# A change to a kernel

A Trainium2 kernel in raw Bass. Each change is traced through the code before it is run; then its result is given, and at the end why.

## The inputs

From the reference program:

~~~python
kernel_name = 'mk_seq_postln_d1_jaxref_r8_e1e9b4'
~~~

The reference program's inputs, by name, type and shape:

~~~text
L0_attn_hidden_states: float32 [4, 1024, 256]
L0_attn_wq: float32 [256, 256]
L0_attn_wk: float32 [256, 64]
L0_attn_wv: float32 [256, 64]
L0_attn_wo: float32 [256, 256]
L0_ffn_gate_w: int32 [1024, 256]
L0_ffn_gate_scale: float32 [1024]
L0_ffn_up_w: int32 [1024, 256]
L0_ffn_up_scale: float32 [1024]
L0_ffn_down_w: int32 [256, 1024]
L0_ffn_down_scale: float32 [256]
~~~

## The kernel

This version passes the check below. Parts that the changes do not touch are left out, as marked.

~~~python
from contextlib import ExitStack
import concourse.bass as bass
from concourse import mybir
B, S, E = 4, 1024, 256
T = B * S
H, HKV, D = 16, 4, 16
G = H // HKV
I = 1024
ZERO_POINT = 128.0
EPS = 1e-5
P = 128
CH = 512
KE = E // P
KI = I // P
HALF = D // 2
PAIRS = B * HKV // 2
UNITS = 2
QH = S // CH
KT = S // P
COMBOS = 3
GROUPS = 2
GROUP = P // GROUPS
ROWS = COMBOS * D
Q_LOADS = 16 * GROUPS * 2
K_LOADS = 16 * GROUPS * 2
SHIFT = 2
SHIFTS = 16 * GROUPS * SHIFT
QT = CH // P
MAXES = G * QT * QH
RING = MAXES + 1
BANKS = 3
LEAD = 12
# ... lines 33 to 46 stand in the diff
f32r = mybir.dt.float32r
i32 = mybir.dt.int32
ALU = mybir.AluOpType
ACT = mybir.ActivationFunctionType
AX = mybir.AxisListType
def layer(nc, x, xT, wq, wkv, wo, gate_w, gate_scale, up_w, up_scale, down_w, down_scale,
          cos, sin_q, cos_k, sin_k, identity, out):
    ctx = ExitStack()
    with ctx:
        def sb(name, shape, dt=fp32, scope=ctx):
            return scope.enter_context(nc.sbuf_tensor(name, shape, dt))
        def sem(name):
            return ctx.enter_context(nc.semaphore(name))
        q_parts = nc.dram_tensor("q_parts", (B * H, 2, D, S), fp32).ap()
        k_parts = nc.dram_tensor("k_parts", (B, 2 * D, HKV, S + CH), fp32).ap()
        sums_d = nc.dram_tensor("sums_d", (UNITS * G, S), fp32).ap()
        inv_d = nc.dram_tensor("inv_d", (UNITS * G, S), fp32).ap()
        v_all = sb("v_all", [P, B * HKV, KT, 2 * D])
        attn = sb("attn", [P, PAIRS, S])
        wo_sb = sb("wo_sb", [P, KE, E])
        wo_h, wo_l = sb("wo_h", [P, KE, E], f32r), sb("wo_l", [P, KE, E], f32r)
        ident = sb("ident", [P, P])
        gate_s, up_s = sb("gate_s", [P, KI]), sb("up_s", [P, KI])
        down_s = sb("down_s", [P, E])
# ... lines 71 to 88 stand in the diff
        down_h, down_l = sb("down_h", [P, KI, E], f32r), sb("down_l", [P, KI, E], f32r)
        sums = sb("sums", [P, PER])
        inv_sums = sb("inv_sums", [P, PER])
        inv_rows = sb("inv_rows", [P, S])
# ... lines 93 to 105 left out
        above = [sb(f"above{c}", [P, CH], fp32, two) for c in range(2)]
        k_max = [sb(f"k_max{s}", [P, S + CH], f32r, two) for s in range(UNITS)]
# ... lines 108 to 129 left out
        y = [v_all[:, TT * c:TT * (c + 1)].rearrange("p u t d -> p u (t d)") for c in range(2)]
        three.close()
        pair_bank = [ctx.enter_context(nc.psum_tensor(f"pair_bank{c}", [P, 2, CH], fp32)) for c in range(2)]
        ring_bank = [ctx.enter_context(nc.psum_tensor(f"ring_bank{c}", [P, CH], fp32)) for c in range(BANKS)]
        pv_bank = ctx.enter_context(nc.psum_tensor("pv_bank", [P, CH], fp32))
# ... lines 135 to 149 stand in the diff
        kv_loaded = [sem(f"kv_loaded{s}") for s in range(UNITS)]
        shift_loaded = [sem(f"shift_loaded{k}") for k in range(HALVES)]
        scores_ready, probs_ready, pv_done = sem("scores_ready"), sem("probs_ready"), sem("pv_done")
        above_ready = sem("above_ready")
        ring_ready, ring_used, row_max_ready = sem("ring_ready"), sem("ring_used"), sem("row_max_ready")
        shift_h_ready = sem("shift_h_ready")
        pv_copied = sem("pv_copied")
        attn_stored = [sem(f"attn_stored{c}") for c in range(QH)]
        sums_loaded, inv_ready, inv_stored, inv_loaded, norm_done = (sem(n) for n in ("sums_loaded", "inv_ready", "inv_stored", "inv_loaded", "norm_done"))
# ... lines 159 to 178 left out
        def blocks(half, t):
            return [(r, (2 if paired(half, t, r) else 0) if i == 0 else 1) for i in range(2) for r in range(GROUPS)]
        readers, places = [], {}
        def place(key, reader):
            places[key] = len(readers)
            readers.append(reader)
        def step(i):
            half, t = divmod(i // 2, KT)
# ... lines 187 to 192 stand in the diff
            where = early[(n, h) if n < BLOCKS else (BLOCKS, HOOKS - 1)]
# ... lines 194 to 205 stand in the diff
            return (half, t) if half < HALVES * PAIRS else None
        def split_at(g):
            n, t = divmod(g, KT)
            return n + 1 if t == SPLIT_AT and n + 1 < HALVES * PAIRS else None
        for g in range(HALVES * PAIRS * KT):
            for e in range(4):
                if e == 1 and split_at(g) is not None:
                    place((split_at(g), "split"), "max")
# ... lines 214 to 220 stand in the diff
        def taken_through(key):
            return ring_used, readers[:places[key] + 1].count("max")
# ... lines 223 to 229 left out
        def bank_of(key):
            return ring_banks[bank_index(places[key])]
# ... lines 232 to 234 left out
        for (half, e), pos in places.items():
            if readers[pos] == "above":
# ... lines 237 to 244 stand in the diff
        def load_q(pair, k, queue):
            s, qh = k // QH, k % QH
            for r in range(GROUPS):
                head = (UNITS * pair + s) * G + 2 * r
                src = q_parts[head:head + 2, :, :, qh * CH:(qh + 1) * CH]
                row = r * GROUP
                queue.dma_start(q_sb[k][row:row + 2 * D].bitcast(fp32), src.rearrange("j c r t -> (c r) j t")).then_inc(q_loaded[k], 16)
                queue.dma_start(q_sb[k][row + 2 * D:row + ROWS].bitcast(fp32), src[:, 0].rearrange("j r t -> r j t")).then_inc(q_loaded[k], 16)
        def load_k(dst, pair, s, done, queue):
            width = S + CH if dst is k_max else S
            for r in range(GROUPS):
                head = UNITS * pair + s
                src = k_parts[head // HKV, :, head % HKV, 0:width]
                row = r * GROUP
                queue.dma_start(dst[s][row + D:row + ROWS].bitcast(fp32), src).then_inc(done[s], 16)
                queue.dma_start(dst[s][row:row + D].bitcast(fp32), src[0:D]).then_inc(done[s], 16)
        block = ctx.enter_context(nc.Block())
        @block.sync
        def _(sp):
            def load_kv(pair, s):
# ... lines 265 to 278 stand in the diff
                sp.wait_ge(*split)
                for r in range(GROUPS):
                    heads = G // GROUPS * QT
                    for o in range(SHIFT):
                        row = r * GROUP + ROWS + o
# ... lines 284 to 328 stand in the diff
                sp.dma_start(dst[:], src).then_inc(weights_loaded, 16)
            def store_pv(pair, k):
                s, qh = k // QH, k % QH
                cols = slice(qh * CH, (qh + 1) * CH)
                sp.wait_ge(pv_copied, HALVES * pair + k + 1)
                for j in range(G):
                    rows = slice(s * 64 + j * D, s * 64 + (j + 1) * D)
                    sp.dma_start(attn[rows, pair, cols], pv_sb[qh][32 * j:32 * j + D, :]).then_inc(attn_stored[qh], 16)
# ... lines 337 to 341 left out
            def spread_inverses(pair):
# ... lines 343 to 345 left out
                sp.dma_start(inv_d.rearrange("h (i u) -> (h i) u", u=PER), inv_sums[:]).then_inc(inv_stored, 16)
                sp.wait_ge(inv_stored, 16 * pair + 16)
# ... lines 348 to 355 stand in the diff
                for k in range(HALVES):
                    n = HALVES * p + k
                    if not (first and k == 0):
                        if not last or k == 0:
# ... lines 360 to 416 left out
            for c in range(2):
                sp.wait_ge(out_stored[c], 16 * (B + c))
        @block.gpsimd
        def _(pool):
            pool.memset(v_all[:, :, :, D:2 * D], 1.0).then_inc(memsets, 1)
            pool.memset(neg_half[:], -0.5).then_inc(memsets, 1)
            pool.wait_ge(memsets, 2)
            for s in range(UNITS):
# ... lines 425 to 477 stand in the diff
                flat_h, flat_l = (t[:].rearrange("p k n -> p (k n)") for t in (w_h, w_l))
                rows = w.shape[0] // 2
                for half in range(2):
                    i = 2 * n + half
                    cols = slice(half * I, (half + 1) * I)
# ... lines 483 to 498 left out
            def normalize_last(c):
                pool.wait_ge(attn_stored[c], 2 * STORES * PAIRS)
                pool.wait_ge(inv_loaded, 16 * UNITS * G * PAIRS)
                part = attn[:, PAIRS - 1, c * CH:(c + 1) * CH]
# ... lines 503 to 555 left out
            def tail_rsqrt(h):
                part = slice(2 * h, 2 * h + 2)
                pool.wait_ge(tail_eps[h], 2)
                pool.tensor_tensor(rstd2[:, part], var_eps2[:, part], neg_half[:, part], ALU.pow).then_inc(tail_rstd[h], 1)
                pool.wait_ge(tail_rstd[h], 1)
                pool.tensor_tensor(offset2[:, part], minus_mean2[:, part], rstd2[:, part], ALU.mult).then_inc(tail_offset[h], 1)
            tail_add(2 * B - 1, 1)
            pool.wait_ge(y_ready, TT * (2 * B - 1))
            for h in range(2):
# ... lines 565 to 606 stand in the diff
            def take_max(half, e):
                t = e // 4
                r, kind = blocks(half, t)[e % 4]
                if kind == 2:
                    return
                bank = entry((half, e))
                qt, i = max_pair(t)
                col = ((GROUPS * r + i) * QT + qt) * QH + kind
                if paired(half, t, r):
                    sem_above, count = taken(places[half, e - GROUPS])
                    dve.wait_ge(sem_above, count)
                    buf = above[(count - 1) % 2]
# ... lines 619 to 622 left out
            def row_maxima(half):
                dve.wait_ge(*taken_through((half, MAXES - 1)))
                dve.tensor_reduce(row_max[half % 2][:], block_max[half % 2][:].rearrange("p (r k) -> p r k", k=QH), AX.X, ALU.max).then_inc(row_max_ready, 1)
            def split_shift(bank, half, index, guard):
                if guard is not None:
                    dve.wait_ge(*guard)
                dve.tensor_copy(shift[half % 2][:, 0, :], bank[0:G * QT, 0:P]).then_inc(shift_h_ready, 1)
                dve.wait_ge(shift_h_ready, index + 1)
                dve.tensor_tensor(shift[half % 2][:, 1, :], bank[0:G * QT, 0:P], shift[half % 2][:, 0, :].bitcast(fp32), ALU.subtract).then_inc(ring_used, 1)
            def early_maxima(n, h):
# ... lines 633 to 638 stand in the diff
                        continue
                    take_max(half, e)
# ... lines 641 to 658 stand in the diff
            for h in range(HOOKS):
                early_maxima(BLOCKS, h)
            def maxima(g):
                for e in range(4):
                    if e == 1 and split_at(g) is not None:
                        half = split_at(g)
                        guard = None if half < 2 else (shift_loaded[(half - 2) % HALVES], SHIFTS * ((half - 2) // HALVES + 1))
# ... lines 666 to 775 left out
            def tail_moments(h):
# ... lines 777 to 783 left out
                part = slice(2 * h, 2 * h + 2)
# ... lines 785 to 788 left out
                dve.tensor_scalar(var_eps2[:, part], mean_var2[:, part, 1], EPS, None, ALU.add).then_inc(tail_eps[h], 1)
            dve.wait_ge(scaled, TT * 2 * B)
            dve.tensor_tensor(y[1][:, 0:2, :], y[1][:, 0:2, :], x1[1][:, 0:2, :], ALU.add).then_inc(tail_sum[0], 1)
# ... lines 792 to 794 left out
            dve.tensor_scalar(y[1][:, TT - 1, :], y[1][:, TT - 1, :], rstd2[:, TT - 1:TT], offset2[:, TT - 1:TT], ALU.mult, ALU.add).then_inc(tail_last, 1)
        @block.scalar
# ... lines 797 to 828 stand in the diff
                    if kind == 2:
                        key = (half, 4 * t + e)
                        act.wait_ge(ring_ready, places[key] + 1)
                        count = taken(places[key])[1]
                        if count > 2:
                            act.wait_ge(*last_reader[count - 2])
                        act.activation(above[(count - 1) % 2][:], bank_of(key), ACT.Relu).then_inc(above_ready, 1)
            def early_takes(n, h, first=0, last=None):
# ... lines 837 to 867 stand in the diff
                    act.activation(x1T_h[c][:, k, :], ring_bank[k][:], ACT.Copy).then_inc(x1T_h_ready, 1)
            def copy_pv(n, k, guard):
                act.wait_ge(pv_done, 8 * n + 8)
                if guard is not None:
                    act.wait_ge(*guard)
                act.activation(pv_sb[k % QH][:], pv_bank[:], ACT.Copy).then_inc(pv_copied, 1)
            def attention(p, first, last):
                for k in range(HALVES):
                    n = HALVES * p + k
                    for t in range(KT):
# ... lines 878 to 885 left out
                        if t == 0 and not (first and k == 0):
                            prev = (k - 1) % HALVES
                            guard = None if first and k < 3 else (attn_stored[prev % QH], 2 * STORES * p + (STORES * ((k - 1) // QH) if k else -STORES))
# ... lines 889 to 923 left out
            each(B, ffn)
            hid_high(2 * B * KI - 1, KI - 1)
            norm2_apply(2 * B - 2, 0)
            for t in range(TT - 1):
                act.wait_ge(tail_offset[t // 2], 1)
# ... lines 929 to 942 stand in the diff
                k, t = half % HALVES, e // 4
                qt, i = max_pair(t)
                r, kind = blocks(half, t)[e % 4]
                rows = slice(r * GROUP, r * GROUP + ROWS)
                pe.matmul(bank, q_sb[k][rows, i, qt * P:(qt + 1) * P], k_max[k // QH][rows, kind * CH:(kind + 1) * CH],
                          start=True, stop=True).then_inc(ring_ready, 1)
            def max_loaded(half):
                k = half % HALVES
                pe.wait_ge(q_loaded[k], Q_LOADS * (half // HALVES + 1))
                if k % QH == 0:
                    pe.wait_ge(kmax_loaded[k // QH], K_LOADS * (half // HALVES + 1))
            def transpose_max(half):
                pe.wait_ge(row_max_ready, half + 1)
# ... lines 956 to 962 stand in the diff
                ins.then_inc(ring_ready, 1)
            def early_work(n, h):
                for key in early[n, h]:
# ... lines 966 to 971 stand in the diff
                        if key[1] == 0:
                            max_loaded(key[0])
                        max_block(*key)
            def project_q(m, j, k):
# ... lines 976 to 993 stand in the diff
                    j, k = divmod(h, KE)
                    if j < 2:
# ... lines 996 to 998 left out
                    if m or h:
                        early_work(*divmod(HOOKS * m + h - 1, HOOKS))
# ... lines 1001 to 1007 stand in the diff
                head = 2 * (n // HALVES) + k // QH
                if t == 0 and not first_use:
                    pe.wait_ge(pv_copied, n)
                for j in range(G):
                    ins = pe.matmul(pv_bank[32 * j:32 * j + 2 * D, :], v_all[:, head, t, :], probs[t % 2][:, 2 * (j % 2) + j // 2, :],
                                    start=(t == 0), stop=(t == KT - 1))
                ins.then_inc(pv_done, 1)
            def project_part(m, c, h, first, count):
                terms = [(t, v, w, k) for t in (0, 1) for v, w in ((attn_h, wo_h), (attn_l, wo_h), (attn_h, wo_l)) for k in range(KE)]
                for q in range(first, first + count):
                    t, v, w, k = terms[q]
                    ins = pe.matmul(ring_bank[h][:, t * E:(t + 1) * E], v[c][:, k, (2 * h + t) * P:(2 * h + t + 1) * P], w[:, k, :],
# ... lines 1020 to 1161 left out
def rope_tables(np):
    inv = (1.0 / np.float32(10000.0) ** (np.arange(0, D, 2, dtype=np.float32) / np.float32(D))).astype(np.float32)
    angle = np.arange(S, dtype=np.float32)[:, None] * inv[None, :]
    return np.cos(angle).T.astype(np.float32), np.sin(angle).T.astype(np.float32)
def kernel(**inputs):
    import numpy as np
    import concourse.bacc as bacc
    from concourse.bass_utils import run_bass_kernel_spmd
# ... lines 1170 to 1183 stand in the diff
        "up_w": a["L0_ffn_up_w"].T,
        "up_scale": a["L0_ffn_up_scale"].reshape(KI, P).T,
        "down_w": a["L0_ffn_down_w"].T,
# ... lines 1187 to 1194 stand in the diff
    nc = bacc.Bacc("TRN2", target_bir_lowering=False, num_devices=1)
    args = [nc.dram_tensor(n, v.shape, mybir.dt.from_np(v.dtype), kind="ExternalInput").ap() for n, v in arrays.items()]
    out = nc.dram_tensor("out", (T, E), fp32, kind="ExternalOutput").ap()
# ... lines 1198 to 1200 left out
~~~

## The check

Each version is built for the chip and then run in the instruction-level simulator with its race detector on. The run must end, and the outputs must be finite and agree with the reference within bounds. A version can fail by a data race, a semaphore race, a deadlock, NaN or inf, wrong values, a read of memory that it has not written, or a refusal by the build. The simulator fills memory that was never written with NaN and refuses most reads of bytes that still belong to an earlier tile.

## Change 1, to the kernel above

~~~diff
--- before.py
+++ after.py
@@ -33,14 +33,15 @@
 SPLIT_AT = 5
 FIRST = 5
 HOOKS = 6
-GAPS = 2
 BLOCKS = 2 * B
 MIXED = (0, 2, 4, 6)
 PER = UNITS * G * S // P
 HALVES = UNITS * QH
 STORES = 16 * (G + 1)
-QK = 3
-PARTS = (3, 4, 7)
+Q_PARTS = 4
+K_PARTS = 3
+STRIP = HKV * HALF
+K_STORES = 2
 LAG = 2
 TT = CH // P
 fp32 = mybir.dt.float32
@@ -71,18 +72,20 @@
         neg_half = sb("neg_half", [P, TT])
         one = ExitStack()
         x_in = [attn[:, m, :].rearrange("p (k c) -> p k c", k=KE) for m in range(BLOCKS)]
-        wq_sb, wkv_sb = sb("wq_sb", [P, KE, E], fp32, one), sb("wkv_sb", [P, KE, 3 * HKV * D], fp32, one)
+        wq_sb, wkv_sb = sb("wq_sb", [P, KE, E], fp32, one), sb("wkv_sb", [P, KE, 2 * HKV * D], fp32, one)
         cos_sb, sinq_sb = sb("cos_sb", [P, S], fp32, one), sb("sinq_sb", [P, S], fp32, one)
         cosk_sb, sink_sb = sb("cosk_sb", [P, CH], fp32, one), sb("sink_sb", [P, CH], fp32, one)
-        by_cos = [sb(f"by_cos{c}", [P, CH], fp32, one) for c in range(QK)]
-        by_sin = [sb(f"by_sin{c}", [P, CH], fp32, one) for c in range(QK)]
+        by_cos = [sb(f"by_cos{c}", [P, CH], fp32, one) for c in range(3)]
+        by_sin = [sb(f"by_sin{c}", [P, CH], fp32, one) for c in range(3)]
         v_rows = [sb(f"v_rows{c}", [P, CH], fp32, one) for c in range(2)]
-        rotated = [sb(f"rotated{c}", [P, CH], fp32, one) for c in range(QK)]
-        rotated_k = [rotated[QK - 1], sb("rotated_k1", [P, CH], fp32, one)]
-        gap = sb("gap", [HKV * D, CH], fp32, one)
+        rotated = [sb(f"rotated{c}", [P, CH], fp32, one) for c in range(2)]
+        rotated_k = sb("rotated_k", [P, CH], fp32, one)
+        key_signs = sb("key_signs", [P, 2, STRIP], fp32, one)
         gap_h, gap_l = sb("gap_h", [HKV * D, CH], f32r, one), sb("gap_l", [HKV * D, CH], f32r, one)
-        high = [sb(f"high{c}", [P, CH], f32r, one) for c in range(2 * QK)]
-        low = [sb(f"low{c}", [P, CH], f32r, one) for c in range(2 * QK)]
+        high = [sb(f"high{c}", [P, CH], f32r, one) for c in range(4)]
+        low = [sb(f"low{c}", [P, CH], f32r, one) for c in range(4)]
+        high_k = [sb(f"high_k{c}", [P, CH], f32r, one) for c in range(2)]
+        low_k = [sb(f"low_k{c}", [P, CH], f32r, one) for c in range(2)]
         one.close()
         gate_h, gate_l = sb("gate_h", [P, KE, I], f32r), sb("gate_l", [P, KE, I], f32r)
         up_h, up_l = sb("up_h", [P, KE, I], f32r), sb("up_l", [P, KE, I], f32r)
@@ -135,15 +138,17 @@
         sum_bank = [pv_bank, ring_bank[2]]
         q_bank = [pair_bank[0][:, 0, :], pair_bank[0][:, 1, :], pair_bank[1][:, 0, :]]
         ring_banks = [ring_bank[0][:], ring_bank[1][:], pair_bank[1][:, 1, :]] + q_bank + [ring_bank[2][:]]
-        kv_bank = [ring_bank[2], pv_bank]
-        proj_loaded, consts_loaded = sem("proj_loaded"), sem("consts_loaded")
+        k_bank, v_bank = ring_bank[2], pv_bank
+        wq_loaded, wkv_loaded, k_tables_loaded = sem("wq_loaded"), sem("wkv_loaded"), sem("k_tables_loaded")
+        q_tables_loaded = [sem(f"q_tables_loaded{c}") for c in range(2)]
         weights_loaded, ident_loaded = sem("weights_loaded"), sem("ident_loaded")
         x_loaded = [sem(f"x_loaded{m}") for m in range(BLOCKS)]
         proj_ready, v_used, v_rows_ready = sem("proj_ready"), sem("v_used"), sem("v_rows_ready")
         parts_ready, rot_ready, hi_ready = sem("parts_ready"), sem("rot_ready"), sem("hi_ready")
-        lo_ready = [sem(f"lo_ready{j}") for j in range(QK)]
-        stored = [sem(f"stored{c}") for c in range(2 * QK)]
-        gap_ready, gap_h_ready, gap_l_ready, gap_stored = (sem(n) for n in ("gap_ready", "gap_h_ready", "gap_l_ready", "gap_stored"))
+        lo_ready = [sem(f"lo_ready{j}") for j in range(2)]
+        stored = [sem(f"stored{c}") for c in range(4)]
+        k_parts_ready, k_rot_ready, k_hi_ready, k_lo_ready, k_stored = (sem(n) for n in ("k_parts_ready", "k_rot_ready", "k_hi_ready", "k_lo_ready", "k_stored"))
+        signs_ready, gap_h_ready, gap_l_ready, gap_stored = (sem(n) for n in ("signs_ready", "gap_h_ready", "gap_l_ready", "gap_stored"))
         memsets, cleared = sem("memsets"), sem("cleared")
         q_loaded = [sem(f"q_loaded{k}") for k in range(HALVES)]
         kmax_loaded = [sem(f"kmax_loaded{s}") for s in range(UNITS)]
@@ -187,6 +192,8 @@
             return [(half, 4 * t + 2 * (i % 2) + r) for r in range(GROUPS)]
         early = {(n, h): [] for n in range(BLOCKS + 1) for h in range(HOOKS)}
         for b in range(B):
+            if b < B - 1:
+                early[2 * b + 2, HOOKS - 2].append(("gap", b))
             early[min(2 * b + 3, BLOCKS), 1].append(("v", b))
         for i in range(2 * LEAD):
             n, h = divmod(FIRST * HOOKS + i, HOOKS)
@@ -194,12 +201,13 @@
             if i == 2 * KT + 1:
                 where.append((0, "split"))
             where.extend(step(i))
+        early[BLOCKS, HOOKS - 1].append(("gap", B - 1))
         for n in range(BLOCKS + 1):
             if n == BLOCKS:
                 wide_from = len(readers)
             for h in range(HOOKS):
                 for key in early[n, h]:
-                    place(key, "v" if key[0] == "v" else "max" if key[1] == "split" else ("above" if blocks(key[0], key[1] // 4)[key[1] % 4][1] == 2 else "max"))
+                    place(key, key[0] if key[0] in ("v", "gap") else "max" if key[1] == "split" else ("above" if blocks(key[0], key[1] // 4)[key[1] % 4][1] == 2 else "max"))
         early_entries = len(readers)
         def maxima_at(g):
             half, t = divmod(g + LEAD, KT)
@@ -214,7 +222,7 @@
                 if maxima_at(g):
                     half, t = maxima_at(g)
                     place((half, 4 * t + e), "above" if blocks(half, t)[e][1] == 2 else "max")
-        ring_taken = {"max": (ring_used, 1), "above": (above_ready, 1), "v": (v_used, 2)}
+        ring_taken = {"max": (ring_used, 1), "above": (above_ready, 1), "v": (v_used, 2), "gap": (gap_l_ready, 1)}
         def taken(pos):
             done, each_time = ring_taken[readers[pos]]
             return done, each_time * readers[:pos + 1].count(readers[pos])
@@ -237,8 +245,6 @@
                 last_reader[taken(pos)[1]] = taken(places[half, e + GROUPS])
         def max_pair(t):
             return t % QT, t // QT
-        def stores(slot):
-            return 16 * 2
         def each(n, body):
             for i in range(n):
                 body(i, i == 0, i == n - 1)
@@ -265,14 +271,18 @@
                 load_k(k_sb, pair, s, kv_loaded, sp)
             def load_x(m):
                 sp.dma_start(x_in[m], xT_v[:, :, m * CH:(m + 1) * CH]).then_inc(x_loaded[m], 16)
+            def load_q_tables(c):
+                cols = slice(c * CH, (c + 1) * CH)
+                for dst, src in ((cos_sb, cos), (sinq_sb, sin_q)):
+                    sp.dma_start(dst[:, cols], src[:, cols]).then_inc(q_tables_loaded[c], 16)
+            sp.dma_start(wq_sb[:], wq.rearrange("(k p) n -> p k n", p=P)).then_inc(wq_loaded, 16)
             load_x(0)
-            for dst, src in ((wq_sb, wq), (wkv_sb, wkv)):
-                sp.dma_start(dst[:], src.rearrange("(k p) n -> p k n", p=P)).then_inc(proj_loaded, 16)
-            for dst, src in ((cos_sb, cos), (sinq_sb, sin_q)):
-                sp.dma_start(dst[:], src).then_inc(consts_loaded, 16)
+            load_q_tables(0)
+            sp.dma_start(wkv_sb[:], wkv.rearrange("(k p) n -> p k n", p=P)).then_inc(wkv_loaded, 16)
+            for dst, src in ((cosk_sb, cos_k), (sink_sb, sin_k)):
+                sp.dma_start(dst[:], src).then_inc(k_tables_loaded, 16)
             load_x(1)
-            for dst, src in ((cosk_sb, cos_k), (sink_sb, sin_k)):
-                sp.dma_start(dst[:], src).then_inc(consts_loaded, 16)
+            load_q_tables(1)
             load_x(2)
             sp.dma_start(ident[:], identity).then_inc(ident_loaded, 16)
             def load_shift(pair, k, split):
@@ -284,45 +294,53 @@
                         dst = q_sb[k][row:row + 1].rearrange("o j (q p) -> o (j q) p", p=P)
                         sp.dma_start(dst.bitcast(fp32), shift[k % 2][r * heads:(r + 1) * heads, o, :].bitcast(fp32)).then_inc(shift_loaded[k], 16)
             def first_loads():
-                for slot in range(2 * QK):
-                    sp.wait_ge(stored[slot], stores(slot))
+                for slot in range(4):
+                    sp.wait_ge(stored[slot], 16 * 2)
+                sp.wait_ge(k_stored, 16 * 2 * K_STORES)
                 sp.wait_ge(gap_stored, 16 * 2)
                 sp.wait_ge(memsets, 6)
                 load_k(k_max, 0, 0, kmax_loaded, sp)
                 load_q(0, 0, sp)
-            def projections(b, first, last):
-                for c in range(2):
-                    cols = slice(c * CH, (c + 1) * CH)
-                    for j in range(QK):
-                        if j == 2 and c == 0 and not first:
-                            store_gap(b - 1)
-                        if j == 1 and 2 < 2 * b + c + 2 < BLOCKS:
-                            load_x(2 * b + c + 2)
-                        if b == 3 and c == 0 and j == 1:
-                            load_kv(0, 0)
-                            load_k(k_max, 0, 1, kmax_loaded, sp)
-                            load_q(0, QH, sp)
-                        if b == 1 and c == 1 and j == 1:
-                            first_loads()
-                        if b == 2 and c == 0 and j == 2:
-                            load_q(0, 1, sp)
-                        if last and c == 1 and j == 1:
-                            load_shift(0, 0, taken_through((0, "split")))
-                        slot = QK * c + j
-                        for part, buf, ready, count in ((0, high, hi_ready, 2 * QK * b + slot + 1), (1, low, lo_ready[j], 2 * b + c + 1)):
-                            sp.wait_ge(ready, count)
-                            if j < 2:
-                                dst = q_parts[H * b:H * (b + 1), part, j * HALF:(j + 1) * HALF, cols]
-                                sp.dma_start(dst, buf[slot][:].bitcast(fp32)).then_inc(stored[slot], 16)
-                            else:
-                                store_k(part, b, cols, buf[slot], stored[slot])
-            def store_k(part, b, cols, buf, done):
-                dst = k_parts[b, part * D:(part + 1) * D, :, cols].rearrange("r h t -> (r h) t")
-                sp.dma_start(dst, buf[0:HKV * D, :].bitcast(fp32)).then_inc(done, 16)
+            def store_q(m, j):
+                b, c = divmod(m, 2)
+                slot = 2 * c + j
+                cols = slice(c * CH, (c + 1) * CH)
+                for part, buf, ready, count in ((0, high, hi_ready, 2 * m + j + 1), (1, low, lo_ready[j], m + 1)):
+                    sp.wait_ge(ready, count)
+                    dst = q_parts[H * b:H * (b + 1), part, j * HALF:(j + 1) * HALF, cols]
+                    sp.dma_start(dst, buf[slot][:].bitcast(fp32)).then_inc(stored[slot], 16)
+            def store_k(b):
+                for part, buf, ready in ((0, high_k, k_hi_ready), (1, low_k, k_lo_ready)):
+                    sp.wait_ge(ready, b + 1)
+                    for a in range(2):
+                        dst = k_parts[b, part * D + a * HALF:part * D + (a + 1) * HALF, :, 0:S].rearrange("r h (c t) -> c (r h) t", c=2)
+                        sp.dma_start(dst, buf[b % 2][a * 2 * STRIP:(a + 1) * 2 * STRIP, :].bitcast(fp32)).then_inc(k_stored, 16)
             def store_gap(b):
                 for part, buf, ready in ((0, gap_h, gap_h_ready), (1, gap_l, gap_l_ready)):
                     sp.wait_ge(ready, b + 1)
-                    store_k(part, b, slice(S, S + CH), buf, gap_stored)
+                    dst = k_parts[b, part * D:(part + 1) * D, :, S:S + CH].rearrange("r h t -> (r h) t")
+                    sp.dma_start(dst, buf[:].bitcast(fp32)).then_inc(gap_stored, 16)
+            def projections(b, first, last):
+                for c in range(2):
+                    m = 2 * b + c
+                    if last and c == 0:
+                        load_kv(0, 0)
+                        load_k(k_max, 0, 1, kmax_loaded, sp)
+                        load_q(0, QH, sp)
+                    store_q(m, 0)
+                    if m + 3 < BLOCKS:
+                        load_x(m + 3)
+                    if m == 3:
+                        first_loads()
+                    if last and c == 1:
+                        load_shift(0, 0, taken_through((0, "split")))
+                    store_q(m, 1)
+                    if c == 0 and not first:
+                        store_gap(b - 1)
+                    if m == 4:
+                        load_q(0, 1, sp)
+                    if c == 1:
+                        store_k(b)
             each(B, projections)
             for dst, src in ((wo_sb, wo.rearrange("(k p) n -> p k n", p=P)), (gate_s, gate_scale),
                              (up_s, up_scale), (down_s, down_scale)):
@@ -348,8 +366,9 @@
                 for h in range(UNITS * G):
                     sp.dma_start(inv_rows[h * D:(h + 1) * D, :], inv_d[h:h + 1].broadcast_to([D, S])).then_inc(inv_loaded, 16)
             store_gap(B - 1)
-            for slot in range(2 * QK):
-                sp.wait_ge(stored[slot], stores(slot) * B)
+            for slot in range(4):
+                sp.wait_ge(stored[slot], 16 * 2 * B)
+            sp.wait_ge(k_stored, 16 * 2 * K_STORES * B)
             sp.wait_ge(gap_stored, 16 * 2 * B)
             sp.wait_ge(v_used, 2 * B)
             def attention(p, first, last):
@@ -425,53 +444,44 @@
                 for r in range(GROUPS):
                     pool.memset(k_sb[s][r * GROUP + GROUP // 2:(r + 1) * GROUP].bitcast(fp32), -1.0).then_inc(memsets, 1)
             pool.wait_ge(memsets, 6)
-            def low_part(n, slot, j, guard):
-                rows = P if j < 2 else HKV * D
-                if guard is not None:
-                    pool.wait_ge(*guard)
-                pool.wait_ge(hi_ready, n + 1)
-                src = rotated[j] if j < 2 else rotated_k[slot // QK]
-                pool.tensor_tensor(low[slot][0:rows], src[0:rows], high[slot][0:rows].bitcast(fp32), ALU.subtract).then_inc(lo_ready[j], 1)
             def rotate(m, j):
-                b, c = divmod(m, 2)
-                rows = P if j < 2 else HKV * D
-                pool.wait_ge(parts_ready, PARTS[-1] * m + PARTS[j])
+                pool.wait_ge(parts_ready, Q_PARTS * m + 3 + j)
                 if m:
-                    pool.wait_ge(lo_ready[j], m if j < 2 else m - 1)
-                if j == QK - 1 and b:
-                    pool.wait_ge(gap_ready, b)
-                dst = rotated[j] if j < 2 else rotated_k[c]
-                pool.tensor_tensor(dst[0:rows], by_cos[j][0:rows], by_sin[j][0:rows], ALU.add if j else ALU.subtract).then_inc(rot_ready, 1)
+                    pool.wait_ge(lo_ready[j], m)
+                pool.tensor_tensor(rotated[j][:], by_cos[j][:], by_sin[j][:], ALU.add if j else ALU.subtract).then_inc(rot_ready, 1)
             def low_of(m, j):
                 b, c = divmod(m, 2)
-                slot = QK * c + j
-                low_part(QK * m + j, slot, j, (stored[slot], stores(slot) * b) if b else None)
-            def key_gap(b):
-                pool.wait_ge(rot_ready, 2 * QK * (b + 1))
-                pool.wait_ge(gap_stored, 16 * 2 * b)
-                pool.tensor_tensor(gap[:], rotated_k[0][0:HKV * D], rotated_k[1][0:HKV * D], ALU.subtract).then_inc(gap_ready, 1)
-            def gap_low(b):
-                pool.wait_ge(gap_h_ready, b + 1)
-                pool.tensor_tensor(gap_l[:], gap[:], gap_h[:].bitcast(fp32), ALU.subtract).then_inc(gap_l_ready, 1)
+                slot = 2 * c + j
+                if b:
+                    pool.wait_ge(stored[slot], 16 * 2 * b)
+                pool.wait_ge(hi_ready, 2 * m + j + 1)
+                pool.tensor_tensor(low[slot][:], rotated[j][:], high[slot][:].bitcast(fp32), ALU.subtract).then_inc(lo_ready[j], 1)
+            def rotate_k(b):
+                pool.wait_ge(k_parts_ready, K_PARTS * (b + 1))
+                if b:
+                    pool.wait_ge(k_lo_ready, b)
+                    pool.wait_ge(ring_ready, places["gap", b - 1] + 1)
+                pool.tensor_tensor(rotated_k[:], by_cos[2][:], by_sin[2][:], ALU.add).then_inc(k_rot_ready, 1)
+            def low_of_k(b):
+                if b > 1:
+                    pool.wait_ge(k_stored, 16 * 2 * K_STORES * (b - 1))
+                pool.wait_ge(k_hi_ready, b + 1)
+                pool.tensor_tensor(low_k[b % 2][:], rotated_k[:], high_k[b % 2][:].bitcast(fp32), ALU.subtract).then_inc(k_lo_ready, 1)
             for m in range(BLOCKS):
                 b, c = divmod(m, 2)
                 rotate(m, 0)
-                if m:
-                    low_of(m - 1, 2)
-                if c == 0 and b > GAPS:
-                    key_gap(b - 1)
+                if c == 0 and b:
+                    low_of_k(b - 1)
                 rotate(m, 1)
                 if m >= FIRST:
                     low_of(m, 0)
                 low_of(m, 1)
-                if c == 0 and b > GAPS:
-                    gap_low(b - 1)
-                rotate(m, 2)
-            low_of(BLOCKS - 1, 2)
-            key_gap(B - 1)
-            gap_low(B - 1)
-            for slot in range(2 * QK):
-                pool.wait_ge(stored[slot], stores(slot) * B)
+                if c == 1:
+                    rotate_k(b)
+            low_of_k(B - 1)
+            for slot in range(4):
+                pool.wait_ge(stored[slot], 16 * 2 * B)
+            pool.wait_ge(k_stored, 16 * 2 * K_STORES * B)
             pool.wait_ge(gap_stored, 16 * 2 * B)
             pool.wait_ge(v_used, 2 * B)
             for n, (w, w_h, w_l) in enumerate(((gate_w, gate_h, gate_l), (up_w, up_h, up_l), (down_w, down_h, down_l))):
@@ -565,42 +575,42 @@
                 tail_rsqrt(h)
         @block.vector
         def _(dve):
-            dve.wait_ge(consts_loaded, 16 * 4)
             for c in range(2):
                 dve.memset(block_max[c][:], -3.0e38).then_inc(cleared, 1)
             dve.wait_ge(cleared, 2)
             def rotary_q(m, j):
                 cols = slice((m % 2) * CH, (m % 2 + 1) * CH)
                 dve.wait_ge(proj_ready, 3 * m + j + 1)
+                if m < 2 and j == 0:
+                    dve.wait_ge(q_tables_loaded[m], 16 * 2)
                 if m and j == 0:
-                    dve.wait_ge(rot_ready, QK * (m - 1) + 2)
+                    dve.wait_ge(rot_ready, 2 * m)
                 src = q_bank[(2 * m + j) % 3]
                 products = [(by_cos[j], cos_sb), (by_sin[1 - j], sinq_sb)]
                 for dst, table in products if j == 0 else products[::-1]:
                     dve.tensor_tensor(dst[:], src, table[:, cols], ALU.mult).then_inc(parts_ready, 1)
-            def rotary_k(m):
-                at, rows, mid = HKV * D * (m % 2), HKV * D, HKV * HALF
-                dve.wait_ge(proj_ready, 3 * m + 3)
-                k_bank = kv_bank[m % 2]
-                if m:
-                    dve.wait_ge(rot_ready, QK * m)
-                dve.tensor_tensor(by_cos[2][0:rows], k_bank[at:at + rows, :], cosk_sb[at:at + rows, :], ALU.mult).then_inc(parts_ready, 1)
-                dve.tensor_tensor(by_sin[2][0:mid], k_bank[at + mid:at + rows, :], sink_sb[at + mid:at + rows, :], ALU.mult).then_inc(parts_ready, 1)
-                dve.tensor_tensor(by_sin[2][mid:rows], k_bank[at:at + mid, :], sink_sb[at:at + mid, :], ALU.mult).then_inc(parts_ready, 1)
+            def rotary_k(b):
+                half = P // 2
+                dve.wait_ge(proj_ready, 3 * (2 * b + 1) + 3)
+                if b == 0:
+                    dve.wait_ge(k_tables_loaded, 16 * 2)
+                else:
+                    dve.wait_ge(k_rot_ready, b)
+                dve.tensor_tensor(by_cos[2][:], k_bank[:], cosk_sb[:], ALU.mult).then_inc(k_parts_ready, 1)
+                dve.tensor_tensor(by_sin[2][0:half], k_bank[half:P, :], sink_sb[half:P, :], ALU.mult).then_inc(k_parts_ready, 1)
+                dve.tensor_tensor(by_sin[2][half:P], k_bank[0:half, :], sink_sb[0:half, :], ALU.mult).then_inc(k_parts_ready, 1)
             def low_first(m):
                 b, c = divmod(m, 2)
                 if b:
-                    dve.wait_ge(stored[QK * c], stores(0) * b)
-                dve.wait_ge(hi_ready, QK * m + 1)
-                dve.tensor_tensor(low[QK * c][:], rotated[0][:], high[QK * c][:].bitcast(fp32), ALU.subtract).then_inc(lo_ready[0], 1)
-            def key_gap(b):
-                dve.wait_ge(rot_ready, 2 * QK * (b + 1))
+                    dve.wait_ge(stored[2 * c], 16 * 2 * b)
+                dve.wait_ge(hi_ready, 2 * m + 1)
+                dve.tensor_tensor(low[2 * c][:], rotated[0][:], high[2 * c][:].bitcast(fp32), ALU.subtract).then_inc(lo_ready[0], 1)
+            def gap_low(b):
+                bank = entry(("gap", b))
+                dve.wait_ge(gap_h_ready, b + 1)
                 if b:
                     dve.wait_ge(gap_stored, 16 * 2 * b)
-                dve.tensor_tensor(gap[:], rotated_k[0][0:HKV * D], rotated_k[1][0:HKV * D], ALU.subtract).then_inc(gap_ready, 1)
-            def gap_low(b):
-                dve.wait_ge(gap_h_ready, b + 1)
-                dve.tensor_tensor(gap_l[:], gap[:], gap_h[:].bitcast(fp32), ALU.subtract).then_inc(gap_l_ready, 1)
+                dve.tensor_tensor(gap_l[:], bank[0:HKV * D, :], gap_h[:].bitcast(fp32), ALU.subtract).then_inc(gap_l_ready, 1)
             def entry(key):
                 dve.wait_ge(ring_ready, places[key] + 1)
                 return bank_of(key)
@@ -633,6 +643,9 @@
                 for key in early[n, h]:
                     if key[0] == "v":
                         continue
+                    if key[0] == "gap":
+                        gap_low(key[1])
+                        continue
                     half, e = key
                     if e == "split":
                         split_shift(entry(key), 0, 0, None)
@@ -641,18 +654,20 @@
                     if e == MAXES - 1:
                         row_maxima(half)
             for m in range(BLOCKS):
+                b, c = divmod(m, 2)
+                if m == 1:
+                    dve.wait_ge(ident_loaded, 16)
+                    strips = ident[:].rearrange("p (a c x) -> p a c x", a=2, c=2)
+                    dve.tensor_tensor(key_signs[:], strips[:, :, 0, :], strips[:, :, 1, :], ALU.subtract).then_inc(signs_ready, 1)
                 early_maxima(m, 0)
                 rotary_q(m, 0)
                 early_maxima(m, 1)
                 early_maxima(m, 2)
                 rotary_q(m, 1)
                 early_maxima(m, 3)
-                if m % 2 == 0 and 0 < m <= 2 * GAPS:
-                    key_gap(m // 2 - 1)
                 early_maxima(m, 4)
-                rotary_k(m)
-                if m % 2 == 0 and 0 < m <= 2 * GAPS:
-                    gap_low(m // 2 - 1)
+                if c == 1:
+                    rotary_k(b)
                 if m < FIRST:
                     low_first(m)
                 early_maxima(m, 5)
@@ -797,32 +812,33 @@
         def _(act):
             def high_part(m, j):
                 b, c = divmod(m, 2)
-                slot = QK * c + j
-                rows = P if j < 2 else HKV * D
-                act.wait_ge(rot_ready, QK * m + j + 1)
+                slot = 2 * c + j
+                act.wait_ge(rot_ready, 2 * m + j + 1)
                 if b:
-                    act.wait_ge(stored[slot], stores(slot) * b)
-                src = rotated[j] if j < 2 else rotated_k[c]
-                act.activation(high[slot][0:rows], src[0:rows], ACT.Copy).then_inc(hi_ready, 1)
-            def copy_v_rows(m):
-                b, c = divmod(m, 2)
-                at = HKV * D * (1 - c)
-                act.wait_ge(proj_ready, 3 * m + 3)
-                if b > 1 and c == 0:
+                    act.wait_ge(stored[slot], 16 * 2 * b)
+                act.activation(high[slot][:], rotated[j][:], ACT.Copy).then_inc(hi_ready, 1)
+            def high_of_k(b):
+                act.wait_ge(k_rot_ready, b + 1)
+                if b > 1:
+                    act.wait_ge(k_stored, 16 * 2 * K_STORES * (b - 1))
+                act.activation(high_k[b % 2][:], rotated_k[:], ACT.Copy).then_inc(k_hi_ready, 1)
+            def copy_v_rows(b):
+                act.wait_ge(proj_ready, 3 * (2 * b + 1) + 3)
+                if b > 1:
                     act.wait_ge(ring_ready, places["v", b - 2] + 1)
-                act.activation(v_rows[b % 2][at:at + HKV * D, :], kv_bank[c][at:at + HKV * D, :], ACT.Copy).then_inc(v_rows_ready, 1)
+                act.activation(v_rows[b % 2][:], v_bank[:], ACT.Copy).then_inc(v_rows_ready, 1)
             def take_v(b):
                 act.wait_ge(memsets, 1)
                 act.wait_ge(ring_ready, places["v", b] + 1)
+                strips = bank_of(("v", b)).rearrange("p (t g c h d) -> p t g c h d", t=TT, g=2, c=2, h=2)
                 for c in range(2):
-                    dst = v_all[:, HKV * b:HKV * (b + 1), c * TT:(c + 1) * TT, 0:D].rearrange("p h t d -> p t h d")
-                    src = bank_of(("v", b)).rearrange("p (t x) -> p t x", t=TT)[:, :, HKV * D * (1 - c):HKV * D * (2 - c)]
-                    act.activation(dst, src.rearrange("p t (h d) -> p t h d", h=HKV), ACT.Copy).then_inc(v_used, 1)
+                    dst = v_all[:, HKV * b:HKV * (b + 1), c * TT:(c + 1) * TT, 0:D].rearrange("p (g h) t d -> p t g h d", g=2)
+                    act.activation(dst, strips[:, :, :, 1 - c], ACT.Copy).then_inc(v_used, 1)
             def gap_high(b):
-                act.wait_ge(gap_ready, b + 1)
+                act.wait_ge(ring_ready, places["gap", b] + 1)
                 if b:
                     act.wait_ge(gap_stored, 16 * 2 * b)
-                act.activation(gap_h[:], gap[:], ACT.Copy).then_inc(gap_h_ready, 1)
+                act.activation(gap_h[:], bank_of(("gap", b))[0:HKV * D, :], ACT.Copy).then_inc(gap_h_ready, 1)
             def difference(half, t, entries=(0, 1)):
                 for e in entries:
                     r, kind = blocks(half, t)[e]
@@ -837,31 +853,30 @@
                 for key in early[n, h][first:last]:
                     if key[0] == "v":
                         take_v(key[1])
+                    elif key[0] == "gap":
+                        gap_high(key[1])
                     elif key[1] != "split" and key[1] % 4 < 2:
                         difference(key[0], key[1] // 4, (key[1] % 4,))
             for m in range(BLOCKS):
-                if m:
-                    copy_v_rows(m - 1)
+                b, c = divmod(m, 2)
+                if c == 0 and b:
+                    copy_v_rows(b - 1)
                 early_takes(m, 0)
                 early_takes(m, 1)
-                if m:
-                    high_part(m - 1, 2)
+                if c == 0 and b:
+                    high_of_k(b - 1)
                 early_takes(m, 2)
                 early_takes(m, 3)
                 high_part(m, 0)
                 early_takes(m, 4)
-                if m % 2 == 0 and m:
-                    gap_high(m // 2 - 1)
                 high_part(m, 1)
                 early_takes(m, 5)
-            copy_v_rows(BLOCKS - 1)
+            copy_v_rows(B - 1)
             for h in range(HOOKS - 1):
                 early_takes(BLOCKS, h)
             early_takes(BLOCKS, HOOKS - 1, 0, 4)
-            high_part(BLOCKS - 1, 2)
-            early_takes(BLOCKS, HOOKS - 1, 4, 12)
-            gap_high(B - 1)
-            early_takes(BLOCKS, HOOKS - 1, 12)
+            high_of_k(B - 1)
+            early_takes(BLOCKS, HOOKS - 1, 4)
             def split_x1T(m, c):
                 for k in range(KE):
                     act.wait_ge(x1T_ready, 2 * m + k + 1)
@@ -929,14 +944,14 @@
                 act.activation(y[1][:, t, :], y[1][:, t, :], ACT.Identity, bias=offset2[:, t:t + 1], scale=rstd2[:, t:t + 1]).then_inc(tail_y[t // 2], 1)
         @block.tensor
         def _(pe):
-            pe.wait_ge(proj_loaded, 16 * 2)
+            pe.wait_ge(wq_loaded, 16)
             def free_bank(key):
                 pos = places[key]
                 before = last_in(bank_index(pos), pos)
                 if before is not None:
                     pe.wait_ge(*taken(before))
                 elif wide_from <= pos < early_entries:
-                    pe.wait_ge(parts_ready, PARTS[-1] * (BLOCKS - 1) + PARTS[1])
+                    pe.wait_ge(parts_ready, Q_PARTS * BLOCKS)
                 return bank_of(key)
             def max_block(half, e):
                 bank = free_bank((half, e))
@@ -956,7 +971,7 @@
                 bank = free_bank((half, "split"))
                 pe.transpose(bank[0:G * QT, 0:P], row_max[half % 2][:], ident[:]).then_inc(ring_ready, 1)
             def transpose_v(b):
-                pe.wait_ge(v_rows_ready, 2 * b + 2)
+                pe.wait_ge(v_rows_ready, b + 1)
                 bank = free_bank(("v", b))
                 for t in range(TT):
                     ins = pe.transpose(bank[:, t * P:(t + 1) * P], v_rows[b % 2][:, t * P:(t + 1) * P], ident[:])
@@ -966,6 +981,8 @@
                     if key[0] == "v":
                         pe.wait_ge(ident_loaded, 16)
                         transpose_v(key[1])
+                    elif key[0] == "gap":
+                        make_gap(key[1])
                     elif key[1] == "split":
                         transpose_max(key[0])
                     else:
@@ -976,18 +993,29 @@
                 i = 2 * m + j
                 if k == 0 and i >= 3:
                     before, which = divmod(i - 3, 2)
-                    pe.wait_ge(parts_ready, PARTS[-1] * before + 2 + 2 * which)
+                    pe.wait_ge(parts_ready, Q_PARTS * before + 2 + 2 * which)
                 ins = pe.matmul(q_bank[i % 3], wq_sb[:, k, j * P:(j + 1) * P], x_in[m][:, k, :], start=(k == 0), stop=(k == KE - 1))
                 if k == KE - 1:
                     ins.then_inc(proj_ready, 1)
             def project_kv(m, k):
-                c = m % 2
-                if k == 0 and m > 1:
-                    pe.wait_ge(parts_ready, PARTS[-1] * (m - 1))
-                    pe.wait_ge(v_rows_ready, m - 1)
-                ins = pe.matmul(kv_bank[c][:], wkv_sb[:, k, HKV * D * c:HKV * D * (c + 2)], x_in[m][:, k, :], start=(k == 0), stop=(k == KE - 1))
+                b, c = divmod(m, 2)
+                if k == 0 and m == 0:
+                    pe.wait_ge(wkv_loaded, 16)
+                if k == 0 and c == 0 and b:
+                    pe.wait_ge(k_parts_ready, K_PARTS * b)
+                    pe.wait_ge(v_rows_ready, b)
+                for strip in range(4):
+                    a, other = strip // 2, strip % 2 != c
+                    col = (HKV * D if other else 0) + a * STRIP
+                    rows = slice(strip * STRIP, (strip + 1) * STRIP)
+                    ins = pe.matmul((v_bank if other else k_bank)[rows, :], wkv_sb[:, k, col:col + STRIP], x_in[m][:, k, :], start=(k == 0), stop=(k == KE - 1))
                 if k == KE - 1:
                     ins.then_inc(proj_ready, 1)
+            def make_gap(b):
+                pe.wait_ge(signs_ready, 1)
+                pe.wait_ge(k_rot_ready, b + 1)
+                bank = free_bank(("gap", b))
+                pe.matmul(bank[0:HKV * D, :], key_signs[:].rearrange("p a x -> p (a x)"), rotated_k[:], start=True, stop=True).then_inc(ring_ready, 1)
             for m in range(BLOCKS):
                 pe.wait_ge(x_loaded[m], 16)
                 for h in range(HOOKS):
@@ -1001,7 +1029,9 @@
             early_work(BLOCKS - 1, HOOKS - 1)
             for h in range(HOOKS):
                 early_work(BLOCKS, h)
-            pe.wait_ge(parts_ready, PARTS[-1] * BLOCKS)
+            pe.wait_ge(parts_ready, Q_PARTS * BLOCKS)
+            pe.wait_ge(k_parts_ready, K_PARTS * B)
+            pe.wait_ge(v_rows_ready, B)
             pe.wait_ge(v_used, 2 * B)
             pe.wait_ge(memsets, 6)
             def pv(g, n, k, t, first_use):
@@ -1170,14 +1200,14 @@
     a = {n: np.asarray(v) for n, v in inputs.items()}
     cos, sin = rope_tables(np)
     by_half = lambda w: w.reshape(E, -1, 2, HALF).transpose(0, 2, 1, 3).reshape(E, -1)
-    by_block = lambda table: np.concatenate([table[:, 0:CH], table[:, CH:S]])
+    by_strip = lambda table: np.repeat(table.reshape(HALF, 2, CH).transpose(1, 0, 2), HKV, axis=1)
     flat = a["L0_attn_hidden_states"].reshape(T, E)
     wk = a["L0_attn_wk"].reshape(E, HKV, D).transpose(0, 2, 1).reshape(E, HKV * D)
     arrays = {
         "x": flat,
         "xT": flat.T,
         "wq": by_half(a["L0_attn_wq"]),
-        "wkv": np.concatenate([wk, a["L0_attn_wv"], wk], axis=1),
+        "wkv": np.concatenate([wk, a["L0_attn_wv"]], axis=1),
         "wo": a["L0_attn_wo"],
         "gate_w": a["L0_ffn_gate_w"].T,
         "gate_scale": a["L0_ffn_gate_scale"].reshape(KI, P).T,
@@ -1187,8 +1217,8 @@
         "down_scale": np.broadcast_to(a["L0_ffn_down_scale"], (P, E)),
         "cos": np.tile(cos, (P // HALF, 1)),
         "sin_q": np.tile(sin, (P // HALF, 1)),
-        "cos_k": by_block(np.tile(np.repeat(cos, HKV, axis=0), (2, 1))),
-        "sin_k": by_block(np.repeat(np.concatenate([sin, -sin]), HKV, axis=0)),
+        "cos_k": np.stack([by_strip(cos), by_strip(cos)]).reshape(P, CH),
+        "sin_k": np.stack([by_strip(sin), -by_strip(sin)]).reshape(P, CH),
         "identity": np.eye(P, dtype=np.float32),
     }
     arrays = {n: np.ascontiguousarray(v) for n, v in arrays.items()}
~~~

### Trace

1. The hunks, in order.
- Constants: `GAPS`, `QK` and `PARTS` go; `Q_PARTS`=4, `K_PARTS`=3, `STRIP`=32 and `K_STORES`=2 come.
- SBUF scope `one`: `rotated` drops to 2, `rotated_k` becomes one [128,512] tile, `key_signs` is new, `gap` goes, and `high_k`/`low_k` are two buffers each.
- PSUM: `k_bank`=ring_bank[2], `v_bank`=pv_bank.
- Semaphores: `wq_loaded`, `wkv_loaded`, the table semaphores, `k_parts_ready`, `k_rot_ready`, `k_hi_ready`, `k_lo_ready`, one `k_stored`, and `signs_ready`.
- Ring: new `("gap", b)` entries, released by `gap_l_ready`.
- Sync: split table loads, `store_q`, `store_k`, `store_gap`.
- Pool: `rotate_k`, `low_of_k`. Vector: `rotary_k`, `gap_low`, `key_signs`. Scalar: `high_of_k`, `copy_v_rows`, `take_v`, `gap_high`. Tensor: strip-wise `project_kv`, `make_gap`.
- Host: `cos_k` and `sin_k` are laid out by strip, and `wkv` loses its second `wk`.

2. Does strip layout agree everywhere? For c=0, strips 0 and 2 give keys and 1 and 3 give values; for c=1 it is the reverse. The key row is a*64 + c*32 + x, with x = r*4 + h. `by_strip` gives [c, r·h, t], stacked over a, which is the same order. `by_sin[2][0:64]` takes rows 64:128 times -sin, and the other half takes +sin, so ADD gives the rotation. The value strip sits at 1-c, and `strips[:, :, :, 1 - c]` reads that. `key_signs[p,a,x]` is I[p,64a+x] - I[p,64a+32+x], so row 32a+x is chunk 0 minus chunk 1, the sign of the old subtraction. Values hold.

3. Do the interleaved starts damage one another? Each strip's output is one 32-partition quadrant. The Trainium skill's PSUM page says `first_mm` clears bits over the bank and the quadrants written, and groups in different quadrants are independent. For k=0, four starts fall on four distinct quadrants, and k=1 accumulates there. c=1 writes the other quadrants of each bank. This closes. Reuse at c=0, b≥1 waits for `k_parts_ready` 3b and `v_rows_ready` b, which are the two readers.

4. Is `take_v` a legal operand? Its view has t,g,h,d behind the partition. The source steps 128,64,16,1 fold to 8 runs of 32; the destination's g,h (512,256) fold to one dimension of 4, leaving three. Whether the builder folds them is not shown, so no refusal follows from the printed lines.

5. Could the ring's wide entries reach ring_bank[2] while keys still sit there? `free_bank` waits only for `Q_PARTS * BLOCKS` = 32. The body of `bank_index` is left out. Later uses follow the explicit waits for `k_parts_ready` 12 and `v_rows_ready` 4. No fault can be read from the printed lines.

6. Gap cycle: at m=2, PE runs `make_gap(0)` on hook (2,4), needing `k_rot_ready` 1 from `rotate_k(0)` at m=1. ACT's `gap_high(0)` then feeds DVE's `gap_low(0)`. `low_of_k(0)` needs `k_hi_ready` 1, which ACT gives before hook 2. At the end, i=18..23 put 12 entries in (8,5), then gap 3; `high_of_k(3)` precedes it. `rotate_k(3)` needs `k_parts_ready` 12, `k_lo_ready` 3 and gap 2 made, all earlier. No cycle appears. `rotated_k` reuse is covered: low follows high, and the gap matmul is awaited through `ring_ready`.

7. Loads: `wq_loaded` 16, `wkv_loaded` 16 at m=0, `q_tables_loaded[m]` 32 and `k_tables_loaded` 32 each precede first reads. `ident_loaded` 16 precedes `key_signs`; `signs_ready` 1 precedes the matmul.

8. `stored[slot]` per slot: each trip adds 32. The next store of the slot follows `hi_ready`, and ACT's `high_part` first waits for `stored[slot]` 32*b. So trip b's increments are all in before trip b+1 can issue, and the threshold identifies one trip.

9. Does `k_stored` have the same property? `store_k(b)` issues four DMAs, 64 in all: b=0 ends at 64, b=1 at 128, b=2 at 192. ACT's `high_of_k(b)` for b>1 and Pool's `low_of_k(b)` wait for 64*(b-1).
- b=2 waits for 64. `first_loads` at m=3 holds sync on `k_stored` 64 before `store_k(1)` is issued, so only trip 0 can meet it. This closes.
- b=3 waits for 128. `store_k(2)` is issued at m=5 after `k_hi_ready` 3 and `k_lo_ready` 3. Those come from `high_of_k(2)` and `low_of_k(2)`, which waited for only 64. Thus `store_k(2)` may issue while `store_k(1)` is in flight.

10. Does another line hold `store_k(2)` behind trip 1? Between m=3 and m=5 sync executes `store_q`, `load_x`, `store_gap(1)` and `load_q(0, 1, sp)`; their waits are on `hi_ready`, `lo_ready`, `gap_h_ready`, `gap_l_ready`. None depends on `k_stored` 128. `gap_stored` and `stored[slot]` count other transfers. The final `k_stored` 256 waits come too late. Nothing closes it.

11. Consequence: increments 65..128 can come partly from trip 2's DMAs. The Trainium skill's DMA page says two in-flight DMAs sharing a semaphore can meet a threshold early, and completion is not FIFO per issuing engine. `high_of_k(3)` then overwrites `high_k[1]`, and `low_of_k(3)` overwrites `low_k[1]`. The wait for 128 itself is ambiguous; simulated timing need not corrupt anything for a detector to report it.

12. Weighing: layouts, quadrants and the gap ring hold. The double-buffered key halves share one store counter, and the wait before trip 3 can be met by trip 1's or trip 2's increments. The forecast is a semaphore race at `k_stored`; the folded `take_v` operand remains a smaller uncertainty.

Verdict before the run: it fails with a semaphore race (chance of passing: 9 in 100).

### Result

The version failed with a semaphore race.

~~~text
SemaphoreRace: Pool (I-1129) waits for semaphore $131 k_stored >= 128, which can be met by SP (I-126) (incremented it to 80), SP (I-127) (incremented it to 96), SP (I-129) (incremented it to 112), SP (I-130) (incremented it to 128) and also by SP (I-157) (incremented it to 144), SP (I-158) (incremented it to 160), SP (I-160) (incremented it to 176), SP (I-161) (incremented it to 192): on hardware the wait may pass after either.
~~~

## Trying a fix

Step 9 found this fault: Pool I-1129 is `low_of_k(3)` waiting for `k_stored` 128; SP I-126 to I-130 are `store_k(1)`, reaching 80 to 128, and I-157 to I-161 are `store_k(2)`, reaching 144 to 192. Sync must await earlier trips before issuing the next.

~~~diff
--- before.py
+++ after.py
@@ -311,4 +311,6 @@
                     sp.dma_start(dst, buf[slot][:].bitcast(fp32)).then_inc(stored[slot], 16)
             def store_k(b):
+                if b:
+                    sp.wait_ge(k_stored, 16 * 2 * K_STORES * b)
                 for part, buf, ready in ((0, high_k, k_hi_ready), (1, low_k, k_lo_ready)):
                     sp.wait_ge(ready, b + 1)
~~~

Each trip's increments now follow the 64 * b that came before, so 128 identifies `store_k(1)` for both Pool and Scalar. The awaited stores are already issued and need no later sync work, so no cycle arises. Waiting on sync delays later loads and stores but changes no count or space. The remaining risk is a fault hidden behind the first message, such as reuse of `ring_bank[2]` through the left-out `bank_index`. Chance of passing: 84 in 100.

The patched version passed the check.

The run confirms that the message was about `k_stored` and that no second fault shows under this check; it was not run on a chip. The patch cures the fault but adds more order than needed. At b=1 `first_loads` has already waited for 64, and at b=3 no wait for 128 needs the added 192. It gives up having `store_k(2)` in flight beside `store_k(1)`, and `store_k(3)` beside `store_k(2)`. The sentence that sync must await earlier trips is too strict. With one counter for each value of `b % 2`, the wait at b=3 would count only `store_k(1)`, and `store_k(2)` would need no wait for it. The forecast's doubt about `bank_index` rested on a left-out body.

## Why change 1 failed

The deciding rule, from the Trainium skill's DMA page, is that a threshold on a semaphore shared by two transfers in flight can be met by the later one.

Before the change, the keys of each chunk had their own slot, whose `high[slot]` and `low[slot]` shared one `stored[slot]`. `high_part` waited for `stores(slot) * b` on it, so every earlier store of that slot had landed before the next could be issued.

The trace in hindsight. Steps 9 and 10 decided it, and both hold: the 64 per batch, the wait that `low_of_k(2)` and `high_of_k(2)` made for only one batch, and no sync wait between `store_k(1)` and `store_k(2)` for the second.

Step 4 left the folding of the `take_v` operand to the builder, and step 5 rested on the left-out `bank_index`. The patched version keeps both places unchanged, so under this check neither fails. In the patched version the wait for 128 does identify `store_k(1)`.

To carry over. When alternating buffers are stored by DMAs that share one counter, check whether the next buffer's stores can be issued before the awaited batch has landed; if they can, the threshold does not identify the buffer.
